# A change to a kernel

A Trainium2 kernel in raw Bass for eight cores. Each change is traced through the code before it is run; then its result is given, and at the end why.

## The inputs

The reference program's inputs, by name, type and shape, before any split over the cores:

~~~text
L0_attn_hidden_states: float32 [1, 2048, 128]
L0_attn_Wq: float32 [128, 128]
L0_attn_bq: float32 [128]
L0_attn_Wk: float32 [128, 128]
L0_attn_bk: float32 [128]
L0_attn_Wv: float32 [128, 128]
L0_attn_bv: float32 [128]
L0_attn_Wo: float32 [128, 128]
L0_attn_bo: float32 [128]
L0_attn_rel_W: float32 [3, 256]
L0_attn_rel_b: float32 [3]
L0_attn_logical_bias: float32 [16, 3]
L0_attn_gate_W: float32 [16, 128]
L0_attn_gate_b: float32 [16]
L0_ffn_Wr1: float32 [128, 64]
L0_ffn_br1: float32 [64]
L0_ffn_ln_scale: float32 [64]
L0_ffn_ln_bias: float32 [64]
L0_ffn_Wr2: float32 [64, 8]
L0_ffn_br2: float32 [8]
L0_ffn_W1: float32 [8, 128, 1024]
L0_ffn_b1: float32 [8, 1024]
L0_ffn_W2: float32 [8, 512, 128]
L0_ffn_b2: float32 [8, 128]
~~~

## The kernel

This version passes the check below. Parts that the changes do not touch are left out, as marked.

~~~python
from contextlib import ExitStack
from dataclasses import dataclass
import concourse.bass as bass
from concourse import mybir
F32 = mybir.dt.float32
F16 = mybir.dt.float16
I32 = mybir.dt.int32
ALU = mybir.AluOpType
ACT = mybir.ActivationFunctionType
AX_X = mybir.AxisListType.X
P = 128
NCORES = 8
S, D = 2048, 128
H, HD = 16, 8
T = S // P
OWN = S // NCORES
QT = OWN // P
NS = 512
# ... lines 19 to 27 left out
UNITS = OWN // UQ
STEPS = UNITS * T
# ... lines 30 to 42 left out
E, F = 8, 512
# ... lines 44 to 53 left out
LATER = [("wvT", D), ("woT", GH * D), ("bv", GH), ("bo", D), ("diag", IB), ("wr1", R1), ("br1", R1), ("lns", R1), ("lnb", R1),
         ("wr2", E), ("br2", E), ("b2", D), ("before", E * E), ("b1", E * 2 * FT)]
# ... lines 56 to 62 left out
def build(nc, x, consts, w1, w2, out):
# ... lines 64 to 66 left out
    with ctx:
# ... lines 68 to 71 left out
        psS = ctx.enter_context(nc.psum_tensor("psS", [P, 2, 2 * NS], F32))
        psO = ctx.enter_context(nc.psum_tensor("psO", [P, NS], F32))
        psM = ctx.enter_context(nc.psum_tensor("psM", [P, 2, NS], F32))
        psX = ctx.enter_context(nc.psum_tensor("psX", [P, NS], F32))
        banks = [psS[:, 0, 0:NS], psS[:, 0, NS:], psS[:, 1, 0:NS], psS[:, 1, NS:],
# ... lines 77 to 127 left out
def improve_root_beside(nc, pool, done, g, t):
    r, v, y = (g[name][:, t:t + 1] for name in ("rstd", "var", "newton"))
    for i in range(ROOT_TURNS):
        pool.wait_ge(done, 4 * i + 3)
        nc.gpsimd.tensor_tensor(y, r, r, ALU.mult).then_inc(done, 1)
        pool.wait_ge(done, 4 * i + 4)
        nc.gpsimd.tensor_tensor(y, y, v, ALU.mult).then_inc(done, 1)
        pool.wait_ge(done, 4 * i + 5)
        nc.gpsimd.tensor_scalar(y, y, -0.5, 1.5, ALU.mult, ALU.add).then_inc(done, 1)
        pool.wait_ge(done, 4 * i + 6)
        nc.gpsimd.tensor_tensor(r, r, y, ALU.mult).then_inc(done, 1)
ROOTED_STEPS = (6, 3 + 4 * ROOT_TURNS)
def layer(nc, sb, sem, g):
    C, xs, banks, cst = g["C"], g["xs"], g["banks"], g["cst"]
    psS, psO, psM, psX = g["psS"], g["psO"], g["psM"], g["psX"]
    stats, mv, rstd, offset = g["stats"], g["mv"], g["rstd"], g["offset"]
    p_dram, a_dram, w1, w2, out = g["p_dram"], g["a_dram"], g["w1"], g["w2"], g["out"]
    with ExitStack() as ctx:
# ... lines 146 to 158 left out
        ones = sb("ones", [P, P], F32, ctx)
# ... lines 160 to 195 left out
        lgt = sb("lgt", [P, QT, E], F32, ctx)
        pairs = sb("pairs", [P, E, E], F32, ctx)
        same = sb("same", [P, E, E], F32, ctx)
        chosen = sb("chosen", [P, QT, E], F32, ctx)
        row = sb("row", [P, QT], F32, ctx)
        apart = sb("apart", [P, QT, E], F32, ctx)
        wts = sb("wts", [P, QT, E], F32, ctx)
        down_wts = sb("down_wts", [P, QT, E], F32, ctx)
        wtT = sb("wtT", [E, QT, P], F32, ctx)
        b1s = sb("b1s", [P, E, 2 * FT], F32, ctx)
        G = sb("G", [P, PACE, P], F32, ctx)
        hid = sb("hid", [P, 2, FT, P], F32, ctx)
        w1p = prob[:, :, :, :, :].rearrange("p t c r k -> p (t c r k)").bitcast(F16).rearrange(
            "p (e a n) -> p e a n", e=E, a=2)
        w2s = pst[:, 1].rearrange("p b k -> p (b k)").bitcast(F32).rearrange("p (e n d) -> p e n d", e=E, n=FT)
# ... lines 211 to 240 left out
        VALUE_BANK = 4
# ... lines 242 to 244 left out
        BUSY_BANK = 0
# ... lines 246 to 248 left out
        HIDDEN = QT * E * FT
# ... lines 250 to 259 left out
        def hidden(n):
            rest, ft = divmod(n, FT)
            t, e = divmod(rest, E)
# ... lines 263 to 272 left out
        with nc.Block() as block:
            @block.sync
            def _(sp):
# ... lines 276 to 338 left out
                def load_w2(i):
# ... lines 340 to 343 left out
                    some = slice(i * E // W2_PIECES, (i + 1) * E // W2_PIECES)
# ... lines 345 to 397 left out
                for t in range(QT):
                    sp.wait_ge(s["acc"], E * (t + 1))
# ... lines 400 to 402 left out
            def _(pool):
                nc.gpsimd.memset(ones[:, :], 1.0).then_inc(s["w_small"], 1)
# ... lines 405 to 421 left out
                for r in range(3):
                    nc.gpsimd.tensor_scalar(dJb[:, r, :], ones[:, :], dJ[:, r:r + 1], 1.0, ALU.mult,
# ... lines 424 to 500 left out
                    lows(0, 1, r, 1, QUARTERS[1])
                diagonal(2)
                queries(3)
                diagonal(3)
                nc.gpsimd.tensor_tensor(xs[:, 0:QT, :], xs[:, 0:QT, :],
                                        C("bo").rearrange("p (a d) -> p a d", a=1).to_broadcast([P, QT, D]),
                                        ALU.add).then_inc(s["bo"], 1)
                b1 = C("b1").rearrange("p (e n) -> p e n", e=E)
                nc.gpsimd.tensor_copy(b1s[:, :, FT:], b1[:, :, FT:]).then_inc(s["b1_sc"], 1)
                nc.gpsimd.tensor_scalar(b1s[:, :, 0:FT], b1[:, :, 0:FT], WSCALE, 1.0, ALU.mult, ALU.mult).then_inc(s["b1_sc"], 1)
                def split_w1(e):
                    raw = w1raw[e % 2]
                    for half in range(2):
                        pool.wait_ge(s[f"w1_in{e % 2}{half}"], 16 * (e // 2 + 1))
                    pieces = [slice(i * W1_PIECE, (i + 1) * W1_PIECE) for i in range(W1_PIECES)]
                    for here in pieces:
                        nc.gpsimd.tensor_scalar(raw[:, here], raw[:, here], WSCALE, 1.0, ALU.mult, ALU.mult).then_inc(s["w_sc"], 1)
                    for i, here in enumerate(pieces):
                        pool.wait_ge(s["w_sc"], W1_PIECES * e + i + 1)
                        nc.gpsimd.tensor_copy(w1p[:, e, 0, here], raw[:, here]).then_inc(s["w_hi"], 1)
                    for i, here in enumerate(pieces):
                        pool.wait_ge(s["w_hi"], W1_PIECES * e + i + 1)
                        nc.gpsimd.tensor_tensor(w1p[:, e, 1, here], raw[:, here], w1p[:, e, 0, here],
                                                ALU.subtract).then_inc(s["w_lo"], 1)
                pool.wait_ge(s["lo"], place(1, 0))
                highs(1, 0)
                lows(1, 0)
                split_w1(0)
# ... lines 529 to 538 stand in the diff
                act.preload_act_table_set("natural_log_exp_and_others")
                def root(c):
                    rough_root(nc, act, s["rs"], g, slice(CT * c, CT * (c + 1)), ROOT_STEPS * c)
                def normalize(c):
                    act.wait_ge(s["rs"], ROOT_STEPS * (c + 1))
                    for t in range(CT * c + ON_DVE, CT * (c + 1)):
                        nc.scalar.activation(xn[:, t, :], xs[:, t, :], ACT.Identity, bias=offset[:, t:t + 1],
                                             scale=rstd[:, t:t + 1]).then_inc(s["xn_act"], 1)
                def tokens(c):
                    act.wait_ge(s["tr"], c + 1)
                    nc.scalar.copy(xT[:, cols(c)], banks[TRANSPOSED[c % 2]]).then_inc(s["xt"], 1)
                def high_keys(c):
                    act.wait_ge(s["kc"], c + 1)
                    nc.scalar.activation(kh[:, cols(c)], banks[KEYS[c]], ACT.Identity, bias=C("bkC")).then_inc(s["kh"], 1)
                def high_queries():
                    act.wait_ge(s["w_q"], 4)
                    for gr in range(GROUPS):
                        act.wait_ge(s["q_ps"], gr // 2 * 2 + 2)
                        nc.scalar.activation(qum[:, gr, :], banks[OWN_QUERIES[gr // 2]][:, gr % 2 * OWN:(gr % 2 + 1) * OWN],
                                             ACT.Identity, bias=bqm[:, gr:gr + 1], scale=C("qmask")).then_inc(s["qum"], 1)
                def relation_exps(c, t):
                    act.wait_ge(s["turn"], 3)
                    if c >= 2:
                        act.wait_ge(s[f"sum{t}"], c - 1)
                    for e in range(4):
                        row = 3 * c + LOGIT_ROW[e]
                        act.wait_ge(s["b_ps"], row + 1)
                        to = relation_sums(t, c)[:, e, :] if e < 2 else ex[:, t, c % 2, e - 2, :]
                        nc.scalar.activation(to, banks[row % 4], ACT.Exp, bias=turn[:, t, e:e + 1],
                                             scale=1.0 if e == 2 else -1.0).then_inc(s["ex"], 1)
                def logarithm(t, c, r, cols=WHOLE):
                    if (t, c) == (0, 1):
                        act.wait_ge(s["sum_last"], cols.stop // NS)
                    else:
                        act.wait_ge(s[f"sum{t}"], c * FC // HALVES + cols.stop // NS)
                    a = prob[:, t, c, r, cols]
                    nc.scalar.activation(a, a, ACT.Ln, bias=1.0).then_inc(s["ln"], 1)
                def probability(t, c, r, cols=WHOLE):
                    act.wait_ge(s["ln"], place(t, c, cols) + r + 1)
                    a = prob[:, t, c, r, cols]
                    nc.scalar.activation(a, a, ACT.Exp, scale=-1.0).then_inc(s["prob"], 1)
                def highs(t, c, r, cols):
                    act.wait_ge(s["prob"], place(t, c, cols) + r + 1)
                    nc.scalar.copy(parts_of(t, c)[:, r, 0, cols], prob[:, t, c, r, cols]).then_inc(s["hi"], 1)
                def probabilities(t, c, cols=WHOLE):
                    for step in (logarithm, probability, highs):
                        for r in range(2):
                            step(t, c, r, cols)
                def values(c):
                    act.wait_ge(s["v_ps"], c + 1)
                    nc.scalar.copy(V[:, CT * c:CT * (c + 1), :, 0:VW - 1],
                                   banks[VALUE_BANK].rearrange("p (t g n) -> p t g n", t=CT, g=H // VH)).then_inc(s["v"], 1)
                root(0)
                normalize(0)
                root(1)
                tokens(0)
                normalize(1)
                root(2)
                high_keys(0)
# ... lines 598 to 615 stand in the diff
                for t in range(QT):
                    relation_exps(1, t)
                probabilities(0, 0)
                values(0)
                relation_exps(2, 0)
                values(1)
                relation_exps(2, 1)
                def top_columns(n):
                    act.wait_ge(s["gate"], 3)
                    act.wait_ge(s["zero_sh"], 1)
                    act.wait_ge(s["sh_ps"], n)
                    for z in range(GH):
                        half = slice(z * UQ, (z + 1) * UQ)
                        nc.scalar.activation(
                            shpad[half, :, :].rearrange("p g (v r) -> p g v r", v=SIDES)[:, :, :, SHIFT_ROW + GH + z],
                            gtop[half, n, :].rearrange("p (g v) -> p g v", v=SIDES), ACT.Copy,
                            scale=-1.0).then_inc(s["sh_top"], 1)
                def shift_rows(n):
                    act.wait_ge(s["sh_ps"], n + 1)
                    act.wait_ge(s["qb"], n + 1)
                    row = SIDE + SHIFT_ROW
                    nc.scalar.activation(qb[row:row + SHIFT_ROWS, n].rearrange("p g z i -> p (g z i)"),
                                         psX[row:row + SHIFT_ROWS, :], ACT.Copy,
                                         scale=1.0 / SHIFT_UNIT).then_inc(s["shrow"], 1)
                values(2)
                top_columns(0)
                relation_exps(3, 0)
                for step in (logarithm, probability):
                    for r in range(2):
                        step(0, 1, r, QUARTERS[0])
                relation_exps(3, 1)
# ... lines 647 to 665 left out
                def copy_tokens(t):
                    act.wait_ge(s["xt2_ps"], t + 1)
                    nc.scalar.copy(xT2[:, t, :], banks[ROUTE[t]][:, 0:P]).then_inc(s["xt2"], 1)
                    act.wait_ge(s["xt2"], t + 1)
                    nc.scalar.copy(xp[:, 0, t, :], xT2[:, t, :]).then_inc(s["x_hi"], 1)
                def column_root(roots):
                    rough_root(nc, act, s[roots], g, slice(0, 1))
                def router_gelu(t):
                    if t == 0:
                        act.wait_ge(s["h0"], 9)
                        nc.scalar.activation(hu[:, :], hu[:, :], ACT.Exp, scale=-2.0 * GELU_SCALE).then_inc(s["gelu_exp"], 1)
                    else:
                        act.wait_ge(s["h1"], 6)
                        nc.scalar.activation(hg[:, 1, :], hr[:, 1, :], ACT.Gelu_apprx_tanh).then_inc(s["hg1"], 1)
                def copy_hidden(t):
                    act.wait_ge(s["hT_ps"], t + 1)
                    nc.scalar.copy(hT[:, t, :], banks[ROUTE[t]][0:R1, 2 * P:3 * P]).then_inc(s["hT"], 1)
                def sigmoid(t):
                    act.wait_ge(s[f"r{t}"], 10)
                    f, scale = ((ACT.Exp, -1.0), (ACT.Tanh, 0.5))[t]
                    nc.scalar.activation(apart[:, t, :], apart[:, t, :], f, scale=scale).then_inc(s["sig"], 1)
                def gelu(n):
                    t, e, ft, _ = hidden(n)
                    act.wait_ge(s["x2ps"], n + 1)
                    if n == 0:
                        act.wait_ge(s["b1_sc"], 2)
                    if n >= PACE:
                        act.wait_ge(s["hd"], n - PACE + 1)
                    nc.scalar.activation(G[:, n % PACE, :], banks[X2_BANKS[n % PACE]][:, 0:P], ACT.Gelu_apprx_tanh,
                                         bias=b1s[:, e, FT + ft:FT + ft + 1], scale=1.0 / WSCALE).then_inc(s["gl"], 1)
                shift_rows(0)
                for r in range(2):
                    highs(0, 1, r, QUARTERS[0])
# ... lines 699 to 709 stand in the diff
                    if n > 0 and j == 0:
                        copy_outputs(n - 1)
                    if n > 0 and j == OUT_TRANSPOSE_AT - 1:
                        copy_transposed(n - 1)
                    if j == SHIFT_AT and n + 1 < UNITS:
# ... lines 715 to 720 stand in the diff
                act.preload_act_table_set("gelu_apprx_tanh_and_others")
                copy_outputs(UNITS - 1)
                beside = {LAST_AT["copy_transposed"]: copy_transposed, LAST_AT["copy_tokens"]: copy_tokens,
                          LAST_AT["router_gelu"]: router_gelu, LAST_AT["copy_hidden"]: copy_hidden,
                          LAST_AT["sigmoid"]: sigmoid}
                for n in range(HIDDEN):
                    gelu(n)
                    if n in beside:
                        beside[n](UNITS - 1 if n == LAST_AT["copy_transposed"] else QT - 1)
            @block.vector
            def _(dve):
                def statistics(c):
                    dve.wait_ge(s[f"x{c}"], 16)
                    tiles = range(CT * c, CT * (c + 1))
                    for t in tiles:
                        nc.vector.bn_stats(stats[:, t, :], xs[:, t, :]).then_inc(s["bn"], 1)
                    for i, t in enumerate(tiles):
                        dve.wait_ge(s["bn"], 2 * CT * c + i + 1)
                        nc.vector.bn_aggr(mv[:, t, :], stats[:, t, :]).then_inc(s["bn"], 1)
                    if c > 0:
                        dve.wait_ge(s["rs"], ROOT_STEPS * (c - 1) + 1)
                    dve.wait_ge(s["bn"], 2 * CT * (c + 1))
                    return slice(CT * c, CT * (c + 1))
                def normalize(c):
                    tiles = slice(CT * c, CT * (c + 1))
                    dve.wait_ge(s["rs"], ROOT_STEPS * c + 6)
                    nc.vector.scalar_tensor_tensor(offset[:, tiles], mv[:, tiles, 0], -1.0, rstd[:, tiles], ALU.mult,
# ... lines 748 to 753 left out
                def low_keys(c):
                    dve.wait_ge(s["kh"], c + 1)
                    nc.vector.scalar_tensor_tensor(kl[:, cols(c)], banks[KEYS[c]], C("bkC"), kh[:, cols(c)], ALU.add,
                                                   ALU.subtract).then_inc(s["kl"], 1)
                tiles = statistics(0)
                variance_with_eps(nc, s["rs"], LN_EPS, g, tiles)
                def relation_terms():
                    dve.wait_ge(s["w_small"], 4)
                    nc.vector.scalar_tensor_tensor(dL[:, 2, :], dL[:, 0, :], 0.0, dL[:, 1, :], ALU.max, ALU.max).then_inc(s["w_top"], 1)
                    dve.wait_ge(s["nat_ps"], 1)
                    dve.wait_ge(s["w_nat"], 3)
                    nat = banks[NATURAL][:, 0:QT * (2 + H)].rearrange("p (t n) -> p t n", t=QT)
                    nc.vector.tensor_tensor(alpha[:, :, :], nat[:, :, 0:2],
                                            drb[:, :].rearrange("p (a n) -> p a n", a=1).to_broadcast([P, QT, 2]),
                                            ALU.add).then_inc(s["nat"], 1)
                    nc.vector.tensor_tensor(gate, nat[:, :, 2:],
                                            C("gateb").rearrange("p (a n) -> p a n", a=1).to_broadcast([P, QT, H]),
                                            ALU.add).then_inc(s["nat"], 1)
                    nat2 = banks[NATURAL][:, P:P + UNITS * HPS].rearrange("p (n h) -> p n h", n=UNITS)
                    nc.vector.tensor_tensor(gate2, nat2,
                                            C("gateb2").rearrange("p (a n) -> p a n", a=1).to_broadcast([P, UNITS, HPS]),
                                            ALU.add).then_inc(s["nat"], 1)
                    dve.wait_ge(s["nat"], 1)
                    nc.vector.tensor_scalar(turn[:, :, 0:2], alpha[:, :, :], -1.0, None, ALU.mult).then_inc(s["turn"], 1)
                    nc.vector.tensor_tensor(turn[:, :, 2], alpha[:, :, 1], alpha[:, :, 0], ALU.subtract).then_inc(s["turn"], 1)
                    nc.vector.tensor_tensor(turn[:, :, 3], alpha[:, :, 0], alpha[:, :, 1], ALU.subtract).then_inc(s["turn"], 1)
                for c in range(FC):
                    if c + 1 < FC:
                        tiles = statistics(c + 1)
# ... lines 783 to 793 stand in the diff
                                                   bqs[:, gr:gr + 1], qum[:, gr, :], ALU.add,
                                                   ALU.subtract).then_inc(s["qud"], 1)
                def sums(c):
                    dve.wait_ge(s["ex"], EXPS * c + 4)
                    a = relation_sums(0, c)
                    nc.vector.tensor_tensor(a, a, ex[:, 0, c % 2, :, :], ALU.add).then_inc(s["add0"], 1)
                    dve.wait_ge(s["add0"], c + 1)
                    nc.vector.tensor_scalar(a, a, CAP, None, ALU.min).then_inc(s["sum0"], 1)
                def maxima(lo, hi):
                    for m in range(lo, min(hi, MAXS)):
                        dve.wait_ge(s["mxs"], m + 1)
                        nc.vector.reduce_max(mx[:, m:m + 1], max_banks[m % len(max_banks)], AX_X).then_inc(s["mxused"], 1)
                def last_values():
                    dve.wait_ge(s["v_ps"], FC)
                    nc.vector.tensor_copy(V[:, CT * (FC - 1):, :, 0:VW - 1],
                                          banks[VALUE_BANK].rearrange("p (t g n) -> p t g n", t=CT, g=H // VH)).then_inc(s["v"], 1)
                def maximum(job):
                    if job.first:
                        dve.wait_ge(s["sh"], GH * job.unit)
                    dve.wait_ge(s["mxs"], job.done)
                    nc.vector.reduce_max(mx[:, job.m:job.m + 1], max_banks[job.bank], AX_X).then_inc(s["mxused"], 1)
                def shift(n):
                    dve.wait_ge(s["mxused"], MAXS * (n + 1))
                    dve.wait_ge(s["zero_sh"], 1)
                    if n > 0:
                        dve.wait_ge(s["sh_ps"], n)
                    for z in range(GH):
                        half = slice(z * UQ, (z + 1) * UQ)
# ... lines 822 to 855 left out
                def token_statistics(t):
# ... lines 857 to 859 left out
                    if t == 0:
                        variance_with_eps(nc, s["rs0"], LN_EPS, g, slice(0, 1))
# ... lines 862 to 872 left out
                def router_statistics(t):
                    dve.wait_ge(s["h_ps"], t + 1)
                    done = s[f"h{t}"]
                    nc.vector.tensor_tensor(hr[:, t, :], banks[ROUTE[t]][:, P:P + R1], C("br1"), ALU.add).then_inc(done, 1)
# ... lines 877 to 881 left out
                def router_variance(t):
                    dve.wait_ge(s[f"h{t}"], 3)
                    if t == 0:
                        variance_with_eps(nc, s["hrs0"], ROUTER_EPS, g, slice(0, 1))
# ... lines 886 to 913 left out
                def rank(t):
# ... lines 915 to 918 left out
                    nc.vector.tensor_tensor(l, banks[ROUTE[t]][:, 3 * P:3 * P + E], C("br2"), ALU.add).then_inc(done, 1)
                    dve.wait_ge(done, 1)
                    mine = l.rearrange("p (e a) -> p e a", a=1).to_broadcast([P, E, E])
                    other = l.rearrange("p (a e) -> p a e", a=1).to_broadcast([P, E, E])
# ... lines 923 to 928 left out
                    nc.vector.tensor_tensor(flat(same), flat(same), C("before"), ALU.mult).then_inc(done, 1)
# ... lines 930 to 939 left out
                def compare(t):
# ... lines 941 to 944 left out
                    nc.vector.scalar_tensor_tensor(apart[:, t, :], l, 2.0, row[:, t:t + 1].to_broadcast([P, E]), ALU.mult,
# ... lines 946 to 959 left out
                def copy_weights(t):
                    dve.wait_ge(s["wT_ps"], t + 1)
                    nc.vector.tensor_copy(wtT[:, t, :], banks[ROUTE[t]][0:E, 0:P]).then_inc(s["wT"], 1)
                def add_b2(t):
# ... lines 964 to 966 left out
                    nc.vector.tensor_tensor(xs[:, t, :], xs[:, t, :], banks[ROUTE[t]][:, 2 * P:3 * P], ALU.add).then_inc(s["b2_in"], 1)
                def gated_hidden(n):
# ... lines 969 to 973 left out
                    nc.vector.scalar_tensor_tensor(hid[:, to % 2, ft, :], banks[X1_BANKS[n % PACE]][:, 0:P],
                                                   b1s[:, e, ft:ft + 1], G[:, n % PACE, :], ALU.add,
                                                   ALU.mult).then_inc(s["hd"], 1)
                def gather(to):
                    t, e = divmod(to, E)
# ... lines 979 to 985 left out
                    nc.vector.scalar_tensor_tensor(xs[:, t, :], banks[SUM_BANK][:, 0:P], down_wts[:, t, e:e + 1], xs[:, t, :],
                                                   ALU.mult, ALU.add).then_inc(s["acc"], 1)
                sums(0)
                low_keys(2)
                maxima(0, 2)
                low_keys(3)
                maxima(2, 4)
                sums(1)
                maxima(4, MAXS)
# ... lines 995 to 997 left out
                for k in range(STEPS):
# ... lines 999 to 1014 left out
                    if k == ROUTE_AT["token_statistics"]:
                        token_statistics(0)
                    if k == ROUTE_AT["token_root"]:
                        improve_column(nc, dve, s["rs0"], g, 0)
                    if k == ROUTE_AT["normalize_tokens"]:
                        normalize_tokens(0)
                    if k == ROUTE_AT["low_tokens"]:
                        low_tokens(0)
                    if k == ROUTE_AT["router_statistics"]:
                        router_statistics(0)
                        router_variance(0)
                    if k == ROUTE_AT["normalize_router"]:
                        improve_column(nc, dve, s["hrs0"], g, 0)
                        normalize_router(0)
                        before_gelu()
                    if k == ROUTE_AT["after_gelu"]:
                        after_gelu()
                    if k == ROUTE_AT["rank"]:
                        rank(0)
                        count(0)
                        choose(0)
                        compare(0)
                    if k == ROUTE_AT["weigh"]:
                        weigh(0)
                last = QT - 1
                beside = {LAST_AT["residual"]: residual, LAST_AT["token_statistics"]: token_statistics,
                          LAST_AT["token_root"]: token_root, LAST_AT["normalize_tokens"]: normalize_tokens,
                          LAST_AT["low_tokens"]: low_tokens, LAST_AT["router_statistics"]: router_statistics,
                          LAST_AT["router_variance"]: router_variance, LAST_AT["router_root"]: router_root,
                          LAST_AT["normalize_router"]: normalize_router, LAST_AT["rank"]: rank, LAST_AT["count"]: count,
                          LAST_AT["choose"]: choose, LAST_AT["compare"]: compare, LAST_AT["weigh"]: weigh,
                          LAST_AT["copy_weights"]: copy_weights, LAST_AT["add_b2"]: add_b2}
                for n in range(HIDDEN):
                    t, e, ft, to = hidden(n)
                    gated_hidden(n)
                    if n == 0:
                        copy_weights(0)
                    if n == 2:
                        add_b2(0)
                    if n == LAST_AT["normalize"]:
                        normalize(UNITS - 1)
                    if n in beside:
                        beside[n](last)
                    if ft == FT - 2 and to > 0:
                        gather(to - 1)
                gather(QT * E - 1)
# ... lines 1061 to 1069 stand in the diff
                        if i < ON_DVE:
                            pe.wait_ge(s["xn"], ON_DVE * c + i + 1)
                        else:
                            pe.wait_ge(s["xn_act"], (CT - ON_DVE) * c + i - ON_DVE + 1)
                        if c >= 2 and t == CT * c:
                            pe.wait_ge(s["xt"], c - 1)
                        ins = nc.tensor.transpose(banks[TRANSPOSED[c % 2]][:, t % CT * P:(t % CT + 1) * P], xn[:, t, :], C("ident"))
                    ins.then_inc(s["tr"], 1)
                def keys(c):
                    pe.wait_ge(s["xt"], c + 1)
                    nc.tensor.matmul(banks[KEYS[c]], C("wkC"), xT[:, cols(c)], start=True, stop=True).then_inc(s["kc"], 1)
                def natural():
                    pe.wait_ge(s["w_nat"], 3)
                    for t in range(QT):
                        ins = nc.tensor.matmul(banks[NATURAL][:, t * (2 + H):(t + 1) * (2 + H)], xT[:, t * P:(t + 1) * P],
                                               wnat[:, 0:2 + H], start=True, stop=True)
                    for n in range(UNITS):
                        for z in range(GH):
                            ins = nc.tensor.matmul(banks[NATURAL][z * UQ:(z + 1) * UQ, P + n * HPS:P + (n + 1) * HPS],
                                                   xT[:, n * UQ:(n + 1) * UQ],
                                                   wnat[:, 2 + H + z * HPS:2 + H + (z + 1) * HPS], start=True, stop=True)
                    ins.then_inc(s["nat_ps"], 1)
                def own_queries():
                    pe.wait_ge(s["w_q"], 4)
                    for gr in range(GROUPS):
                        pe.wait_ge(s["kl"], gr // 2 + 1)
                        nc.tensor.matmul(banks[OWN_QUERIES[gr // 2]][:, gr % 2 * OWN:(gr % 2 + 1) * OWN], wqs[:, gr, :],
                                         xT[:, 0:OWN], start=True, stop=True).then_inc(s["q_ps"], 1)
                def logits(c, r):
                    row = 3 * c + r
                    if row == NATURAL:
                        pe.wait_ge(s["nat"], 3)
                    if row >= 4:
                        before = divmod(row - 4, 3)
                        pe.wait_ge(s["ex"], EXPS * before[0] + ROW_FREE[before[1]])
                    nc.tensor.matmul(banks[row % 4], dJb[:, r, :], xT[:, cols(c)], start=True, stop=True).then_inc(s["b_ps"], 1)
                def values(c):
# ... lines 1107 to 1110 left out
                    for t in range(CT):
                        ins = nc.tensor.matmul(banks[VALUE_BANK][:, t * P:(t + 1) * P],
# ... lines 1113 to 1119 left out
                def maxima(lo, hi):
                    for m in range(lo, hi):
                        if m == 0:
                            pe.wait_ge(s["qb"], 1)
                        if m == THIRD:
                            pe.wait_ge(s["kl"], 3)
                        if m >= len(max_banks):
                            pe.wait_ge(s["mxused"], m - len(max_banks) + 1)
                        max_product(0, m, max_banks[m % len(max_banks)])
                def maximum(job):
# ... lines 1130 to 1132 left out
                    max_product(job.unit, job.m, max_banks[job.bank])
                def keep_busy(bank, times, width=NS):
                    for _ in range(times):
                        nc.tensor.matmul(banks[bank][:, 0:width], kst[:, 0, 0:P], kst[:, 0, 0:width], start=True, stop=True)
# ... lines 1137 to 1247 left out
                def transpose_tokens(t):
# ... lines 1249 to 1251 left out
                    nc.tensor.transpose(banks[ROUTE[t]][:, 0:P], xn2[:, t, :], C("ident")).then_inc(s["xt2_ps"], 1)
                def router_hidden(t):
                    pe.wait_ge(s["xt2"], t + 1)
                    nc.tensor.matmul(banks[ROUTE[t]][:, P:P + R1], xT2[:, t, :], C("wr1"), start=True, stop=True).then_inc(s["h_ps"], 1)
                def transpose_hidden(t):
                    pe.wait_ge(s[f"hg{t}"], 1)
                    nc.tensor.transpose(banks[ROUTE[t]][0:R1, 2 * P:3 * P], hg[:, t, :], C("ident")).then_inc(s["hT_ps"], 1)
                def router_logits(t):
                    pe.wait_ge(s["hT"], t + 1)
                    nc.tensor.matmul(banks[ROUTE[t]][:, 3 * P:3 * P + E], hT[:, t, :], C("wr2")[0:R1, :],
                                     start=True, stop=True).then_inc(s["l_ps"], 1)
                def transpose_weights(t):
                    pe.wait_ge(s[f"w{t}"], 1)
                    nc.tensor.transpose(banks[ROUTE[t]][0:E, 0:P], wts[:, t, :], C("ident")).then_inc(s["wT_ps"], 1)
                def weighted_b2(t):
                    pe.wait_ge(s["wT"], t + 1)
                    nc.tensor.matmul(banks[ROUTE[t]][:, 2 * P:3 * P], wtT[:, t, :], C("b2")[0:E, :],
                                     start=True, stop=True).then_inc(s["b2_ps"], 1)
                def up(n):
                    t, e, ft, _ = hidden(n)
# ... lines 1272 to 1275 left out
                    if n < 2:
                        pe.wait_ge(s["exps"], STEPS - 1 + n)
                    if n == 2:
                        pe.wait_ge(s["osb"], UNITS)
                    for half, done, used, bank in ((1, "x2ps", "gl", X2_BANKS[n % PACE]), (0, "x1ps", "hd", X1_BANKS[n % PACE])):
# ... lines 1281 to 1283 left out
                        for k, (wpart, xpart) in enumerate(((0, 0), (0, 1), (1, 0))):
                            ins = nc.tensor.matmul(banks[bank][:, 0:P], w1p[:, e, wpart, here], xp[:, xpart, t, :],
                                                   start=k == 0, stop=k == 2)
                        ins.then_inc(s[done], 1)
                def down(to, ft):
                    t, e = divmod(to, E)
                    pe.wait_ge(s["hd"], FT * to + ft + 1)
                    if t == 0 and e % (E // W2_PIECES) == 0 and ft == 0:
                        pe.wait_ge(s["w2_in"], 16 * (e * W2_PIECES // E + 1))
                    if to == 0 and ft == 0:
                        pe.wait_ge(s["b2_in"], 1)
                    if to > 0 and ft == 0:
                        pe.wait_ge(s["acc"], to)
                    ins = nc.tensor.matmul(banks[SUM_BANK][:, 0:P], hid[:, to % 2, ft, :], w2s[:, e, ft, :],
                                           start=ft == 0, stop=ft == FT - 1)
                    if ft == FT - 1:
                        ins.then_inc(s["yps"], 1)
                spin(SPIN[0])
                pe.wait_ge(s["bn"], 2 * CT)
                spin(SPIN[1])
                pe.wait_ge(s["rs"], ROOT_STEPS - 1)
                spin(SPIN[2])
                pe.wait_ge(s["first"], 16)
                tokens(0)
                spin(SPIN[3])
                keys(0)
                natural()
                tokens(1)
                pe.wait_ge(s["w_rel"], 3)
# ... lines 1313 to 1332 stand in the diff
                maxima(7, 8)
                pe.wait_ge(s["later"], 16)
                values(0)
                maxima(8, 10)
                logits(2, 2)
                maxima(10, 13)
                logits(3, 0)
                pe.wait_ge(s["k_in1"], K_INS)
                maxima(13, 17)
                values(1)
                maxima(17, 22)
                values(2)
                maxima(22, 24)
                logits(3, 1)
                maxima(24, 26)
                logits(3, 2)
                maxima(26, 28)
                values(3)
                for m in range(28, MAXS):
                    maxima(m, m + 1)
                    keep_busy(BUSY_BANK, WARM[0])
                pe.wait_ge(s["v_ones"], 1)
                pe.wait_ge(s["ex"], EXPS * FC)
                keep_busy(BUSY_BANK, WARM[1])
                shift_transpose(0)
                keep_busy(BUSY_BANK, WARM[2])
                for k in range(2):
                    own_biases(k)
                beside = {ROUTE_AT["transpose_tokens"]: transpose_tokens, ROUTE_AT["router_hidden"]: router_hidden,
                          ROUTE_AT["transpose_hidden"]: transpose_hidden, ROUTE_AT["router_logits"]: router_logits}
                for k in range(STEPS):
# ... lines 1364 to 1392 left out
                    if k in beside:
                        beside[k](0)
                other_biases(STEPS - 1)
                times_v(STEPS - 2)
                up(0)
                times_v(STEPS - 1)
                up(1)
                outputs(UNITS - 1)
                beside = {LAST_AT["out_transpose"]: out_transpose, LAST_AT["out_project"]: out_project,
# ... lines 1402 to 1404 left out
                for n in range(2, HIDDEN):
# ... lines 1406 to 1414 left out
                    if n in beside:
                        beside[n](UNITS - 1 if n == LAST_AT["out_transpose"] else QT - 1)
                for part in range(FT):
                    down(QT * E - 1, part)
# ... lines 1419 to 1428 left out
class Maximum:
    unit: int
    m: int
    bank: int
    first: bool
    free: int
    done: int
def maxima_jobs():
    at, done, used = [[] for _ in range(STEPS)], MAXS, [MAXS, MAXS, MAXS]
    for n in range(1, UNITS):
        begin = 0 if n == 1 else T * (n - 2) + SHIFT_AT
        lone = LONE_AT if n == 1 else ()
        pairs = PAIRS - len(lone) // SIDES
        for p in range(pairs):
            k = begin + p
            places = [(SIDES * p + v, v) for v in (1, 0)]
            if k in lone:
                places.append((SIDES * pairs + lone.index(k), THIRD))
            for m, bank in places:
                done += 1
                at[k].append(Maximum(n, m, bank, not at[k] and p == 0, used[bank], done))
                used[bank] = done
    return at
MAXIMA_AT = maxima_jobs()
ROUTE_AT = {"token_statistics": 41, "token_root": 43, "normalize_tokens": 44, "transpose_tokens": 46, "copy_tokens": 46,
            "low_tokens": 47, "router_hidden": 48, "router_statistics": 48, "normalize_router": 50, "router_gelu": 54,
            "after_gelu": 54, "transpose_hidden": 57, "copy_hidden": 57, "router_logits": 58, "rank": 58, "sigmoid": 62,
            "weigh": 62}
LAST_AT = {"normalize": 1, "out_transpose": 4, "copy_transposed": 4, "out_project": 5, "residual": 5, "token_statistics": 6,
           "token_root": 7, "normalize_tokens": 13, "transpose_tokens": 15, "copy_tokens": 15, "low_tokens": 16,
           "router_hidden": 17, "router_statistics": 17, "router_variance": 18, "router_root": 19, "normalize_router": 25,
           "router_gelu": 27, "transpose_hidden": 29, "copy_hidden": 29, "router_logits": 31, "rank": 31, "count": 32,
# ... lines 1461 to 1467 stand in the diff
          "attn_rel_b", "attn_logical_bias", "attn_gate_W", "attn_gate_b", "ffn_Wr1", "ffn_br1", "ffn_ln_scale",
          "ffn_ln_bias", "ffn_Wr2", "ffn_br2", "ffn_b1", "ffn_b2"]
def kernel(**inputs):
    import numpy as np
    import concourse.bacc as bacc
    from concourse.bass_utils import run_bass_kernel_spmd
    g = {n: np.asarray(inputs["L0_" + n]) for n in _NAMES}
    packed = np.zeros((P, N_CONST), np.float32)
    def put(name, a):
        packed[:, AT[name]] = a
    put("wvT", g["attn_Wv"].T)
    def by_tile(a):
        return a.reshape(SIDES, GROUPS, GH, HD, -1)
    put("wkC", by_tile(g["attn_Wk"]).transpose(0, 2, 3, 1, 4).reshape(D, D).T)
    put("bkC", by_tile(g["attn_bk"]).transpose(0, 2, 3, 1, 4).reshape(D, 1))
    wo = g["attn_Wo"].T.reshape(VP, GH, HD, D).transpose(0, 2, 1, 3)
    packed[:VP * HD, AT["woT"]] = wo.reshape(VP * HD, GH * D)
    def by_side(a):
        return a.reshape(SIDES, GROUPS, GH, -1).transpose(2, 1, 0, 3)
    gate_w = by_side(g["attn_gate_W"]).reshape(H, D)
    put("gateT", np.concatenate([g["attn_gate_W"], gate_w]).T)
    put("relI", g["attn_rel_W"][:, :D].T)
    put("relJ", g["attn_rel_W"][:, D:].T)
    wq = by_tile(g["attn_Wq"]).reshape(SIDES, GROUPS, PIECE, D).transpose(1, 0, 2, 3)
    bq = by_tile(g["attn_bq"]).reshape(SIDES, GROUPS, PIECE, 1).transpose(1, 0, 2, 3)
    wq_rows = np.zeros((GROUPS, SIDES, 4, PIECE, D), np.float32)
    bq_rows = np.zeros((GROUPS, SIDES, 4, PIECE, 1), np.float32)
    for piece in (0, 1, 3):
        wq_rows[:, :, piece] = wq
        bq_rows[:, :, piece] = bq
# ... lines 1498 to 1520 left out
    packed[:E, AT["b2"]] = g["ffn_b2"]
    put("before", np.tri(E, E, -1, dtype=np.float32).reshape(1, -1))
    put("b1", g["ffn_b1"].reshape(E, 2 * FT, P).transpose(2, 0, 1).reshape(P, -1))
# ... lines 1524 to 1533 left out
~~~

## The check

Each version is built for the chip and then run in the instruction-level simulator with its race detector on. The run must end, and the outputs must be finite and agree with the reference within bounds. A version can fail by a data race, a semaphore race, a deadlock, NaN or inf, wrong values, a read of memory that it has not written, or a refusal by the build. The simulator fills memory that was never written with NaN and refuses most reads of bytes that still belong to an earlier tile.

## Change 1, to the kernel above

~~~diff
--- before.py
+++ after.py
@@ -529,10 +529,11 @@
                 highs(1, 1)
                 lows(1, 1)
                 pool.wait_ge(s["lo"], place(1, 1) + 2)
-                for e in range(1, E):
+                for e in range(1, E - 1):
                     split_w1(e)
-                for roots in ("rs1", "hrs1"):
-                    improve_root_beside(nc, pool, s[roots], g, QT - 1)
+                improve_root_beside(nc, pool, s["rs1"], g, QT - 1)
+                split_w1(E - 1)
+                improve_root_beside(nc, pool, s["hrs1"], g, QT - 1)
             @block.scalar
             def _(act):
                 act.dma_start(cst[:, 0:N_FIRST], g["consts"][:, 0:N_FIRST]).then_inc(s["first"], 16)
@@ -598,18 +599,18 @@
                 tokens(1)
                 normalize(2)
                 root(3)
+                high_keys(1)
                 act.wait_ge(s["nat"], 3)
                 nc.scalar.activation(gates[:, :], gates[:, :], ACT.Exp, scale=-1.0).then_inc(s["gexp"], 1)
                 act.wait_ge(s["gexp"], 1)
                 nc.scalar.activation(gates[:, :], gates[:, :], ACT.Ln, bias=1.0).then_inc(s["gexp"], 1)
                 act.wait_ge(s["gexp"], 2)
                 nc.scalar.activation(gates[:, :], gates[:, :], ACT.Exp, scale=-1.0).then_inc(s["gexp"], 1)
-                high_keys(1)
                 tokens(2)
                 normalize(3)
-                relation_exps(0, 0)
                 high_queries()
                 tokens(3)
+                relation_exps(0, 0)
                 high_keys(2)
                 relation_exps(0, 1)
                 high_keys(3)
@@ -699,11 +700,13 @@
                 top_columns(1)
                 pieces = [(step, 0, 1, r, QUARTERS[1]) for step in (logarithm, probability, highs) for r in range(2)]
                 pieces += [(step, 1, c, r) for c in range(HALVES) for step in (logarithm, probability) for r in range(2)]
-                beside = dict(zip((0, 1, 2, 3, 4, 5, 7, 8, 10, 11, 13, 15, 17, 19), pieces))
-                beside.update({ROUTE_AT["copy_tokens"]: (copy_tokens, 0), ROUTE_AT["router_gelu"]: (router_gelu, 0),
-                               ROUTE_AT["copy_hidden"]: (copy_hidden, 0), ROUTE_AT["sigmoid"]: (sigmoid, 0),
-                               ROUTE_AT["token_statistics"] + 1: (column_root, "rs0"),
-                               ROUTE_AT["router_statistics"] + 1: (column_root, "hrs0")})
+                pieces_at = [[] for _ in range(STEPS)]
+                for k, piece in zip((0, 0, 1, 1, 2, 3, 7, 8, 10, 11, 13, 15, 17, 19), pieces):
+                    pieces_at[k].append(piece)
+                beside = {ROUTE_AT["copy_tokens"]: (copy_tokens, 0), ROUTE_AT["router_gelu"]: (router_gelu, 0),
+                          ROUTE_AT["copy_hidden"]: (copy_hidden, 0), ROUTE_AT["sigmoid"]: (sigmoid, 0),
+                          ROUTE_AT["token_statistics"] + 1: (column_root, "rs0"),
+                          ROUTE_AT["router_statistics"] + 1: (column_root, "hrs0")}
                 for k in range(STEPS):
                     n, j = divmod(k, T)
                     exps(k)
@@ -715,6 +718,8 @@
                         shift_rows(n + 1)
                         if n + 2 < UNITS:
                             top_columns(n + 2)
+                    for step, *which in pieces_at[k]:
+                        step(*which)
                     if k in beside:
                         step, *which = beside[k]
                         step(*which)
@@ -783,11 +788,11 @@
                     if c == 3:
                         relation_terms()
                         low_keys(0)
+                        low_keys(1)
                     root(c)
                     normalize(c)
                     if c + 1 < FC:
                         variance_with_eps(nc, s["rs"], LN_EPS, g, tiles)
-                low_keys(1)
                 for gr in range(GROUPS):
                     dve.wait_ge(s["qum"], gr // 2 * 2 + 2)
                     nc.vector.scalar_tensor_tensor(qud[:, gr, :], banks[OWN_QUERIES[gr // 2]][:, gr % 2 * OWN:(gr % 2 + 1) * OWN],
@@ -1061,9 +1066,9 @@
             @block.tensor
             def _(pe):
                 pe.wait_ge(s["w_small"], 1)
-                def spin(times):
+                def spin(times, bank=BUSY_BANK):
                     for _ in range(times):
-                        nc.tensor.matmul(banks[BUSY_BANK][:, 0:P], ones[:, :], ones[:, :], start=True, stop=True)
+                        nc.tensor.matmul(banks[bank][:, 0:P], ones[:, :], ones[:, :], start=True, stop=True)
                 def tokens(c):
                     for t in range(CT * c, CT * (c + 1)):
                         i = t - CT * c
@@ -1313,20 +1318,20 @@
                 logits(0, 0)
                 keys(1)
                 tokens(2)
-                for r in range(1, 3):
-                    logits(0, r)
+                logits(0, 1)
                 own_queries()
                 tokens(3)
+                logits(0, 2)
                 keys(2)
                 keys(3)
                 logits(1, 0)
+                logits(1, 1)
+                spin(SPIN[4], VALUE_BANK)
                 pe.wait_ge(s["kl"], 2)
                 pe.wait_ge(s["k_in0"], K_INS)
                 maxima(0, 2)
-                logits(1, 1)
-                maxima(2, 3)
                 logits(1, 2)
-                maxima(3, 5)
+                maxima(2, 5)
                 logits(2, 0)
                 maxima(5, 7)
                 logits(2, 1)
@@ -1461,7 +1466,7 @@
            "choose": 33, "compare": 34, "sigmoid": 36, "weigh": 37, "transpose_weights": 40, "copy_weights": 40,
            "weighted_b2": 43, "add_b2": 43}
 WARM = (2, 3, 4)
-SPIN = (16, 9, 3, 2)
+SPIN = (16, 9, 3, 2, 3)
 B2_BEFORE = (LAST_AT["add_b2"] - 2) // FT
 DOWN_AT = ((), (0, 1), (2, 3), ())
 _NAMES = ["attn_Wq", "attn_bq", "attn_Wk", "attn_bk", "attn_Wv", "attn_bv", "attn_Wo", "attn_bo", "attn_rel_W",
~~~

### Trace

1. The hunks in order.
- Pool: `split_w1(E - 1)` moves between the `rs1` and `hrs1` root improvements (raw slot 1; `w_sc`, `w_hi`, `w_lo`).
- ACT prologue: `high_keys(1)` moves before the gates chain, and `relation_exps(0, 0)` moves after `high_queries()` and `tokens(3)` (`kh`, `ex`, `xt`).
- ACT main loop: the pieces go at steps 0,0,1,1,2,3,7,... and run before `beside[k]` (`ln`, `prob`, `hi`).
- DVE: `low_keys(1)` moves into c == 3, before `root(3)` (`kl`).
- PE: `spin` gains a bank argument.
- PE prologue: `logits(0, 2)` comes after `tokens(3)`, `logits(1, 1)` comes directly after `logits(1, 0)`, a new `spin(SPIN[4], VALUE_BANK)` writes bank 4, and `logits(1, 2)` precedes `maxima(2, 5)`.
- `SPIN` gains a fifth entry, 3.

2. Pool. Does `improve_root_beside(... s["rs1"] ...)` before the last split form a cycle? It needs `rs1` to reach 3, which comes after DVE reaches hidden step 6. HIDDEN = 2·8·FT, and `DOWN_AT` has four entries, so FT = 4. Step 6 is t 0, e 1, and needs only experts 0 and 1. Expert 7 is first needed at `up(28)`. The `rs1` result is used by step 13 and `hrs1` by step 25. `split_w1(7)` waits for its DMA halves and Pool's own semaphores. The weight-load issue lines are left out, but their consumers keep the same expert order. Nothing in the printed lines makes a cycle.

3. DVE and ACT keys. `low_keys(1)` at c == 3 waits `kh` 2. ACT reaches `high_keys(1)` after `normalize(2)` (`rs` from DVE c == 2) and `root(3)` (the variance issued at the end of c == 2). It waits `kc` 2, which PE raises after `logits(0, 0)`. That may wait `nat` 3 if NATURAL is 0. `relation_terms()` raises `nat` before either `low_keys`. `keys(1)` needs `xt` 2, already copied by ACT `tokens(1)`. The chain closes, and DVE then runs `root(3)` and `normalize(3)`.

4. ACT continues: the gates chain waits `nat` 3, which has been raised. `tokens(2)` waits `tr` 3; PE does it after `keys(1)`, with `xn` from chunk 2. `high_queries` waits `q_ps` 2 and 4; PE reaches `own_queries` after `logits(0, 1)`, with `kl` 1 and 2 raised in step 3. ACT `tokens(3)` waits `tr` 4, which follows `own_queries` and `xn` of chunk 3, neither of which needs an exponential. Then `relation_exps(0, 0)` waits for rows 0, 1 and 2. `logits(0, 2)` follows `tokens(3)` on PE with no `ex` wait, since row 2 is below 4. DVE `sums(0)` waits `ex` 4, which follows. No deadlock here.

5. PE `logits(1, 1)`: row = 4, bank 0, `before = divmod(0, 3)` = (0, 0), so it waits `ex >= ROW_FREE[0]`. The value is left out. To free bank 0 from both t it must cover an exponential of `relation_exps(0, 1)`, so 5 or more and at most 8. `logits(1, 2)` is row 5, bank 1, waiting `ROW_FREE[1]`. ACT reaches all eight exponentials after `high_keys(2)`, and PE issued `keys(2)` before. No cycle.

6. New `spin(3, 4)`: three matmuls write `banks[4][:, 0:128]` with `start=True`. `ones` is fp32 [128,128], legal for both operands. It has no wait of its own. What lives in bank 4 then? `KEYS`, `OWN_QUERIES` and `TRANSPOSED` are defined in left-out lines, so their placement must be derived from printed waits.

7. Derivation. Logit rows 0 to 3 take banks 0 to 3 without any `kl`, `qum` or `qud` wait (the only extra is `nat`). So no live key or query projection can be in those banks at that point: `logits(1, 0)` follows `own_queries`, `keys(2)` and `keys(3)`, and PE has not yet waited for the readers of rows 0 to 2. `OWN_QUERIES` takes two full banks (2·256 fp32 = 2 KiB each). `keys(2)` and `keys(3)` wait only `xt` 3 and 4, which say nothing about DVE's `qud` reads of the query banks. PSUM has eight banks, so the two query banks, `KEYS[2]` and `KEYS[3]` must fill 4, 5, 6 and 7. Bank 4 is therefore occupied.

8. Which one? Before `maxima`, PE waits `kl` 2 and, at `m == THIRD`, `kl` 3, while `m == 0` waits `qb` 1. The maxima alternate with `values` in `VALUE_BANK`, so bank 4 is not one of the maxima banks; these are the query banks and `KEYS[2]`. That leaves `KEYS[3]` = 4. The guard before `values(0)` is in left-out lines 1107 to 1110, but the spin is issued before it.

9. The readers of bank 4 after `keys(3)`: ACT `high_keys(3)` reads `banks[KEYS[3]]` after `kc` 4, and DVE `low_keys(3)` reads it after `kh` 4. ACT issues `relation_exps(0, 1)` (ex 5 to 8) and only then `high_keys(3)`. PE passes `logits(1, 1)` with `ex` at most 8 and starts the spin. Even with 8, ACT's read may still be pending. DVE's is later still: `sums(0)`, `low_keys(2)`, `maxima(0, 2)`, `low_keys(3)`. That DVE `maxima(0, 2)` waits for `mxs` from PE `maxima(0, 2)`, issued after the spin. So DVE's read always follows PE's overwrite in program dependence, and `kl[:, 1536:1664]` would take the ones product, 128.0, in place of the keys.

10. Does the conclusion survive another placement? With `KEYS[2]` in bank 4, `low_keys(2)` is unordered with the spin, since `ex` comes from ACT. With a query bank in 4, the DVE `qud` read is unordered, because `pe.wait_ge(s["kl"], 2)` stands after the spin and covers no `qud`. Each placement leaves a reader with no edge. The Trainium skill, PSUM page, says engines are to be guarded by bank and quadrant, and simultaneous use of one is a collision.

11. Remaining places. ACT pieces: 14 positions for 6 + 8 pieces. Steps 0 and 1 hold the logarithms and then the probabilities of `QUARTERS[1]`; each waits for `sum_last` or for ACT's own earlier `ln`. The order of `ln`, `prob` and `hi` is unchanged, and no step collides with a `beside` key in a way that drops an entry. `maxima(2, 5)` covers the same m as before.

12. Weighing. The fault is the new spin into bank 4 while projected keys there are still to be read by ACT and DVE. No semaphore orders PE's write against ACT's `high_keys(3)`. Wrong key lows would follow, but the unordered write and read should be reported first. The placement rests on deduction from waits rather than on the left-out definitions. The forecast is a data race.

Verdict before the run: it fails with a data race (chance of passing: 7 in 100).

### Result

The version failed with a data race.

~~~text
PsumBankConflict: PSUM bank conflict (core 0): PE WRITE(psO) and the earlier Activation READ(psO) both use PSUM bank 4, partitions 0-31, and nothing orders them: the earlier instruction is Activation instruction #40 and engine PE is only synchronized with Activation instructions through #36.
Prior Instruction I-640 : ACT Activation wait:S[a_kc]>=4 out=[dt.float16@pst_set+9728:[[16384, 128], [1, 512]]] in=[dt.float32@psO_set:[[512, 128], [1, 512]], dt.float32@cst_set+256:[[1963, 128], [1, 1]], 1, 0] func=ActivationFunctionType.Identity  update:S[a_kh]++1
Current Instruction I-2195 :  PE Matmult out=[dt.float32@psO_set:[[512, 128], [1, 128]]] in=[dt.float32@ones_set:[[128, 128], [1, 128]], dt.float32@ones_set:[[128, 128], [1, 128]]] start_tensor_calc=True stop_tensor_calc=True tile_size=(128, 128) tile_position=(0, 0) 
~~~

## Trying a fix

Step 9 found it: PE I-2195 is the spin into `VALUE_BANK`, and Activation #40, I-640, is `high_keys(3)`. PE is synchronized only through #36. Bank 1 is the next logit bank, so the spin needs its `ROW_FREE[1]` wait, which requires nothing from the maxima.

~~~diff
--- before.py
+++ after.py
@@ -1327,5 +1327,6 @@
                 logits(1, 0)
                 logits(1, 1)
-                spin(SPIN[4], VALUE_BANK)
+                pe.wait_ge(s["ex"], ROW_FREE[1])
+                spin(SPIN[4], 1)
                 pe.wait_ge(s["kl"], 2)
                 pe.wait_ge(s["k_in0"], K_INS)
~~~

`logits(1, 2)` already writes bank 1 behind this same `ex` count, and nothing else printed uses the bank in between, so the three products only replace row 1, whose exponentials are counted. ACT reaches them after `high_keys(2)`, whose `keys(2)` PE has issued, so no cycle appears. Bank 4 keeps its keys. The remaining risk is a fault further on that this one hid, such as the earlier probability pieces against the left-out DVE lines. Chance of passing: 87 in 100.

The patched version passed the check.

The run confirms that `spin(SPIN[4], 1)` behind `ROW_FREE[1]` is ordered and closes no cycle; the patched version was not run on a chip. The patch cures the fault and keeps the filler. It gives up an overlap: the filler and `maxima(0, 2)` now also stand behind that `ex` count, which only `logits(1, 2)` needed. That the count covers row 1's readers and needs no maxima was a guess at the left-out `ROW_FREE`, which the pass supports. Not all of row 1's exponentials come after `high_keys(2)`, as the try has it: those of `relation_exps(0, 0)` stand before it and only those of `relation_exps(0, 1)` after it, which still closes no cycle.

## Why change 1 failed

A filler matmul writes its bank like any other product, with `start=True` as a plain overwrite, so it needs the same order against the bank's last readers as a real product. The rule comes from the message and from the Trainium skill's PSUM page, by which a PE write and a ScalarE read in one bank and quadrant at once collide.

Before the change, the printed lines have no filler in this stretch; `values(0)` was the next writer of bank 4 that they show, likely guarded in left-out lines.

A chip would be harmed (not run): besides a possible collision, the keys that DVE's `low_keys(3)` still has to read are overwritten.

The trace in hindsight. The forecast was right. Step 9 decided it. Steps 7 and 8 derived `KEYS[3]` = 4 from waits because the bank tables are left out; the message confirms it, so the alternative placements in step 10 fall away. Step 5's open `ROW_FREE[0]` stays unprinted; 5 fits the message, likely. Step 5 is loose in saying that ACT reaches all eight exponentials after `high_keys(2)`: the first four stand before it, and its finding of no cycle is unaffected. Step 9's second victim, DVE's `low_keys(3)`, is not named by the message; the patched version spares it too, since its spin writes bank 1. The absence of a deadlock claimed in steps 2 to 5 is borne out by the patched version, which keeps those reorderings.

To carry over. When a filler matmul is added to keep PE busy, list every access of ACT and DVE to its PSUM bank. Each one that must come first has to be covered, directly or through a chain, by a wait that PE has already passed, and each one that must come later has to wait for the filler. A wait on an instruction that ACT issues before the reader does not cover the reader.
